# A change to a kernel

A Trainium2 kernel in Tile for eight cores. Each change is traced through the code before it is run; then its result is given, and at the end why.

## The inputs

From the reference program:

~~~python
kernel_name = 'mk_xattn_seq_d1_seqx_r4_edb9d5'
~~~

The reference program's inputs, by name, type and shape, before any split over the cores:

~~~text
x: bfloat16 [8, 256, 256]
ctx_1024: bfloat16 [8, 256, 256]
mask_BxSxS2_fk0: bfloat16 [8, 256, 256]
L0_xattn_Wq: bfloat16 [256, 256]
L0_xattn_bq: bfloat16 [256]
L0_xattn_Wk: bfloat16 [256, 256]
L0_xattn_bk: bfloat16 [256]
L0_xattn_Wv: bfloat16 [256, 256]
L0_xattn_bv: bfloat16 [256]
L0_xattn_Wo: bfloat16 [256, 256]
L0_xattn_bo: bfloat16 [256]
L0_xattn_Wg: bfloat16 [256, 256]
L0_xattn_bg: bfloat16 [256]
L0_xattn_W1: bfloat16 [1024, 256]
L0_xattn_b1: bfloat16 [1024]
L0_xattn_W2: bfloat16 [256, 1024]
L0_xattn_b2: bfloat16 [256]
L0_xattn_g1: bfloat16 [256]
L0_xattn_be1: bfloat16 [256]
L0_xattn_g2: bfloat16 [256]
L0_xattn_be2: bfloat16 [256]
~~~

## The kernel

This version passes the check below.

~~~python
from contextlib import ExitStack
import concourse.bass as bass
import concourse.tile as tile
from concourse import mybir
from concourse.masks import make_identity
from concourse.libnrt import CoreAddress, get_dma_mask_from_physical
from concourse.replica_groups import logical_to_physical_core_id
F32 = mybir.dt.float32
BF = mybir.dt.bfloat16
ACT = mybir.ActivationFunctionType
ALU = mybir.AluOpType
ENG = mybir.EngineType
PFX = "L0_xattn_"
GROUPS = [list(range(8))]
LOW, MIN_RC, MAX_RC = 1.0e-34, 1.0e-34, 1.0e33
SHIFT = -74.0
def mask_to_rank0(rank):
    return get_dma_mask_from_physical(logical_to_physical_core_id(rank, 0), logical_to_physical_core_id(0, 0))
def input_shard_spec():
    b = (("core_a", "core_b", "hbm"), None, None)
    return {"x": b, "ctx_1024": b, "mask_BxSxS2_fk0": b}
def kernel(tc, ins, outs):
    nc = tc.nc
    out = outs[0]
    W = {k: ins[PFX + k] for k in ("Wq", "bq", "Wk", "bk", "Wv", "bv", "Wo", "bo", "Wg", "bg", "W1", "b1", "W2", "b2", "g1", "be1", "g2", "be2")}
    with ExitStack() as st:
        cp = st.enter_context(tc.sbuf_pool(name="const", bufs=1))
        wk = st.enter_context(tc.sbuf_pool(name="work", bufs=2))
        pp = st.enter_context(tc.sbuf_pool(name="pexp", bufs=4))
        ps = st.enter_context(tc.psum_pool(name="ps", bufs=1))
        res = cp.tile([128, 2, 256], BF, name="res")
        with tc.manual_schedule(engines={ENG.Pool, ENG.PE, ENG.Activation, ENG.DVE}):
            last, good, redo = compute(nc, tc, ins, W, cp, wk, pp, ps, res)
        tc.hold_ready_signals(GROUPS, behind=last.ins)
        res2 = cp.tile([128, 2, 256], BF, name="res2")
        ok = nc.values_load(good[0:1, 0:1], min_val=0, max_val=1)
        with tc.If(ok < 1):
            redo(res2)
        fine = nc.values_load(good[0:1, 0:1], engines=(ENG.Pool, ENG.SP), min_val=0, max_val=1)
        with tc.If(fine < 1):
            nc.sync.dma_start(out=res[:], in_=res2[:])
        every = [cp.tile([128, 8, 256], BF, name=f"every{s}") for s in range(2)]
        n_inc = sum(bin(mask_to_rank0(r)).count("1") for r in range(1, 8))
        with tc.collective(replica_groups=GROUPS, shared_outs=[e[:] for e in every], sems=2) as cc:
            for arm in tc.SwitchCoreId([ENG.Pool, ENG.SP], n=512):
                rank = arm.logical % 8
                if rank == 0:
                    cc.wait_entry_barrier(synchronizes=[e[:] for e in every])
                    nc.sync.dma_start(out=out[0].rearrange("(s p) d -> p s d", p=128), in_=res[:])
                    for s in range(2):
                        cc.wait_inc(cc.sems[s], n_inc, acquire=[every[s][:]])
                        nc.sync.dma_start(out=out[1:8, s * 128:(s + 1) * 128, :].rearrange("b p d -> p b d"), in_=every[s][:, 1:8, :])
                else:
                    base = arm.logical - rank
                    tp = logical_to_physical_core_id(base, arm.node_id_4)
                    tgt = CoreAddress.from_physical(tp)
                    for s in range(2):
                        cc.remote_dma(every[s][:, rank, :], res[:, s, :], remote_sem=cc.sems[s], pid=tgt.pnc, routing_id=tgt.rid,
                                      dma_engine_mask=get_dma_mask_from_physical(arm.pa.phys, tp))
def compute(nc, tc, ins, W, cp, wk, pp, ps, res):
    V, A, P, T = nc.vector, nc.scalar, nc.gpsimd, nc.tensor
    mm = T.matmul
    x_sb = cp.tile([128, 2, 256], BF, name="x_sb")
    nc.sync.dma_start(out=x_sb[:, 0, :], in_=ins["x"][0, :128, :])
    A.dma_start(out=x_sb[:, 1, :], in_=ins["x"][0, 128:, :])
    m_sb = cp.tile([128, 2, 256], BF, name="m_sb")
    nc.sync.dma_start(out=m_sb[:], in_=ins["mask_BxSxS2_fk0"][0].rearrange("(s p) t -> p s t", p=128))
    A.preload_act_table_set("natural_log_exp_and_others")
    WT = {}
    for n, src, kk, oo in (("Wq", W["Wq"][:, :], 2, 256), ("Wk", W["Wk"][:, :], 2, 256), ("Wv", W["Wv"][:, :], 2, 256), ("Wo", W["Wo"][:, :], 2, 256),
                           ("ctx", ins["ctx_1024"][0], 2, 256), ("Wg", W["Wg"][:, :], 2, 256), ("W1", W["W1"][:, :], 2, 1024)):
        WT[n] = cp.tile([128, kk, oo], BF, name=n + "T")
        nc.sync.dma_start_transpose(out=WT[n][:], in_=src)
    count = [0]
    def bank(i, shape, dt, name):
        count[0] += 1
        return ps.tile(shape, dt, name=f"{name}_{count[0]}", offset=int(2048 * i))
    z = cp.tile([128, 128], BF, name="z")
    V.memset(z[:], 0.0)
    def keep_busy(*widths, b=0):
        wps = bank(b, [128, 4, 128], F32, "wps")
        for w in widths:
            mm(wps[:, :w, :], lhsT=z[:], rhs=z[:, None, :].to_broadcast([128, w, 128]), start=True, stop=True)
    keep_busy(4, 4, 4, 4, 4, 4, 2)
    iot = cp.tile([128, 8], mybir.dt.int32, name="iot")
    P.iota(iot[:], pattern=[[-16, 8]], base=0, channel_multiplier=1)
    par = [cp.tile([6 + 6 * g, 128], BF, name=f"par{g}") for g in range(2)]
    bt = cp.tile([128, 1792], BF, name="bt")
    V.memset(bt[:], 0.0)
    BO = {"bv": 0, "bo": 256, "b2": 512, "b1": 768}
    rows = {"g1": (0, 0), "be1": (0, 2), "bq": (0, 4), "g2": (1, 0), "be2": (1, 2), "b1": (1, 4)}
    def load_par(n):
        g, r = rows[n]
        P.dma_start(out=par[g][r:r + W[n].shape[0] // 128, :], in_=W[n][:].rearrange("(k p) -> k p", p=128))
    def load_bias(n):
        P.dma_start(out=bt[0:1, BO[n]:BO[n] + W[n].shape[0]], in_=W[n][:].rearrange("(o d) -> o d", o=1))
    for n in ("g1", "be1", "bq"):
        load_par(n)
    ident = cp.tile([128, 128], BF, name="ident")
    make_identity(nc, ident[:])
    va = cp.tile([128, 2, 16, 17], BF, name="va")
    low = cp.tile([128, 8, 17], BF, name="low")
    def pool_loads(names):
        for n in names:
            if n == "bg":
                P.dma_start(out=bt[1:2, 256:512], in_=W["bg"][:].rearrange("(o d) -> o d", o=1))
            elif n in rows:
                load_par(n)
            else:
                load_bias(n)
    def pool_constants():
        P.memset(va[:, :, :, 16:17], 1.0)
        P.memset(low[:], 0.0)
        P.memset(low[0:1, :, 16:17], LOW)
    pool_loads(("bv",))
    pm = cp.tile([128, 8], F32, name="pm")
    ge = cp.tile([128, 8], F32, name="ge")
    V.tensor_scalar(ge[:], iot[:], 0, None, op0=ALU.is_ge)
    V.tensor_scalar(pm[:], iot[:], 15, None, op0=ALU.is_le)
    V.tensor_tensor(pm[:], pm[:], ge[:], op=ALU.mult)
    par2 = cp.tile([128, 2], F32, name="par2")
    V.tensor_reduce(par2[:], pm[:].rearrange("p (g e) -> p e g", e=2), axis=mybir.AxisListType.X, op=ALU.add)
    c_neg1e9 = cp.tile([128, 1], F32, name="c_neg1e9")
    V.memset(c_neg1e9[:], -1.0e9)
    c_eps = cp.tile([128, 1], F32, name="c_eps")
    V.memset(c_eps[:], 1e-5)
    ones = cp.tile([128, 128], BF, name="ones")
    V.memset(ones[:], 1.0)
    sel2 = cp.tile([128, 128], BF, name="sel2")
    def bias(ps, n):
        mm(ps, lhsT=sel2[:], rhs=bt[:, BO[n]:BO[n] + 256], start=True, stop=False)
    def biasT(ps, n, o, first):
        mm(ps, lhsT=bt[:, BO[n] + o:BO[n] + o + 128], rhs=sel2[:, :ps.shape[-1]], start=first, stop=False)
    mv = cp.tile([128, 2, 2], F32, name="mv1")
    st1 = cp.tile([128, 2, 6], F32, name="st1")
    rstd1 = cp.tile([128, 2, 1], F32, name="rstd1")
    def ln1_stats(s):
        V.bn_stats(st1[:, s, :], x_sb[:, s, :])
    def ln1_aggr(s):
        V.bn_aggr(mv[:, s, :], st1[:, s, :])
        A.activation(rstd1[:, s, :], mv[:, s, 1:2], ACT.Ln, bias=c_eps[:], scale=1.0)
    def ln1_exp(s):
        A.activation(rstd1[:, s, :], rstd1[:, s, :], ACT.Exp, scale=-0.5)
    mneg = cp.tile([128, 2, 256], BF, name="mneg")
    ln1_stats(0)
    V.tensor_scalar(sel2[:], iot[:, 0:1].to_broadcast([128, 128]), 1, None, op0=ALU.is_le)
    ln1_aggr(0)
    ln1_exp(0)
    ln1_stats(1)
    ln1_aggr(1)
    V.tensor_scalar(mneg[:], m_sb[:], -1.0, 4.0e9, op0=ALU.add, op1=ALU.mult)
    pool_loads(("bo", "bg", "g2", "be2", "b1"))
    for n in ("b1", "b2"):
        nc.sync.dma_start(out=bt[0:1, BO[n]:BO[n] + W[n].shape[0]], in_=W[n][:].rearrange("(o d) -> o d", o=1))
    WT["W2"] = cp.tile([128, 8, 256], BF, name="W2T")
    nc.sync.dma_start_transpose(out=WT["W2"][:], in_=W["W2"][:, :])
    pool_constants()
    wT = cp.tile([128, 2, 256], BF, name="wT")
    mT_ps = bank(4, [128, 2, 256], BF, "mT_ps")
    def turn_mask(q):
        for t in range(2):
            T.transpose(mT_ps[:, t, q * 128:(q + 1) * 128], m_sb[:, q, t * 128:(t + 1) * 128], ident[:])
    turn_mask(0)
    w0 = cp.tile([128, 2], BF, name="w0")
    A.activation(w0[:], mT_ps[:, :, 0], ACT.Exp, bias=c_neg1e9[:], scale=1.0e9)
    ln1_exp(1)
    prm = [cp.tile([128, 6 + 6 * g], F32, name=f"prm{g}") for g in range(2)]
    pps = [None, None]
    def tr_prm(g):
        n = par[g].shape[0]
        pps[g] = bank(5 - g, [128, n], BF, "pps")
        T.transpose(pps[g][:], par[g][:], ident[:n, :n])
    def make_prm(g):
        if g == 0:
            A.activation(prm[g][:], pps[g][:], ACT.Identity)
        else:
            V.tensor_copy(prm[g][:], pps[g][:])
    def col(n, i):
        g, r = rows[n]
        return prm[g][:, r + i:r + i + 1]
    keep_busy(2)
    tr_prm(0)
    xh = cp.tile([128, 2, 256], BF, name="xh")
    psT = [[bank(6 - 4 * s + k, [128, 128], BF, "psT") for k in range(2)] for s in range(2)]
    xnT = cp.tile([128, 2, 256], BF, name="xnT")
    kT = cp.tile([128, 2, 256], BF, name="kT")
    qm = cp.tile([128, 2, 2, 256], BF, name="qm")
    def ln1(s):
        V.tensor_scalar(xh[:, s, :], x_sb[:, s, :], mv[:, s, 0:1], rstd1[:, s, :], op0=ALU.subtract, op1=ALU.mult)
    def ln1_turn(s):
        for k in range(2):
            T.transpose(psT[s][k][:], xh[:, s, k * 128:(k + 1) * 128], ident[:])
    def ln1_evac(s):
        A.activation(xnT[:, 0, s * 128:(s + 1) * 128], psT[s][0][:], ACT.Identity, bias=col("be1", 0), scale=col("g1", 0))
        V.tensor_scalar(xnT[:, 1, s * 128:(s + 1) * 128], psT[s][1][:], col("g1", 1), col("be1", 1), op0=ALU.mult, op1=ALU.add)
    def proj(o, n, m, ss=slice(0, 256)):
        for k in range(2):
            mm(o, lhsT=WT[n][:, k, m * 128:(m + 1) * 128], rhs=xnT[:, k, ss], start=(k == 0), stop=(k == 1))
    def proj_k(o, m, ss=slice(0, 256), start=True, stop=False):
        for k in range(2):
            mm(o, lhsT=WT["Wk"][:, k, m * 128:(m + 1) * 128], rhs=xnT[:, k, ss], start=start and k == 0, stop=stop and k == 1)
    def mean_off(o, m, start=False, stop=True):
        for k in range(2):
            mm(o, lhsT=WT["Wk"][:, k, m * 128:(m + 1) * 128], rhs=xm[:, k:k + 1].to_broadcast([128, o.shape[-1]]),
               start=start and k == 0, stop=stop and k == 1)
    zs = bank(0, [128, 1], F32, "zs")
    xs = bank(1, [128, 2], F32, "xs")
    rz = cp.tile([128, 1], F32, name="rz")
    xg = cp.tile([128, 2], F32, name="xg")
    xm = cp.tile([128, 2], BF, name="xm")
    ln1(0)
    ln1_turn(0)
    V.tensor_scalar(w0[:], w0[:], 1.0e-6, None, op0=ALU.max)
    for t in range(2):
        mm(zs[:], lhsT=ones[:], rhs=w0[:, t:t + 1], start=(t == 0), stop=(t == 1))
    ln1(1)
    for k in range(2):
        for t in range(2):
            mm(xs[:, k:k + 1], lhsT=xh[:, t, k * 128:(k + 1) * 128], rhs=w0[:, t:t + 1], start=(t == 0), stop=(t == 1))
    ln1_turn(1)
    turn_mask(1)
    make_prm(0)
    V.reciprocal(rz[:], zs[:])
    ln1_evac(0)
    V.scalar_tensor_tensor(xg[:], xs[:], rz[:], prm[0][:, 0:2], op0=ALU.mult, op1=ALU.mult)
    ln1_evac(1)
    V.scalar_tensor_tensor(xm[:], xg[:], -1.0, prm[0][:, 2:4], op0=ALU.mult, op1=ALU.subtract)
    A.activation(wT[:, :, 0:128], mT_ps[:, :, 0:128], ACT.Exp, bias=c_neg1e9[:], scale=1.0e9)
    q00 = bank(0, [128, 128], F32, "q")
    q1 = bank(7, [128, 256], F32, "q")
    k0 = [bank((5, 1)[t], [128, 128], F32, "k") for t in range(2)]
    k1 = bank(6, [128, 256], F32, "k")
    proj(q00[:], "Wq", 0, slice(0, 128))
    def make_qm(m, q, s0, n):
        V.scalar_tensor_tensor(qm[:, m, :, s0:s0 + n], q[:, None, :].to_broadcast([128, 2, n]), col("bq", m),
                               par2[:, :, None].to_broadcast([128, 2, n]), op0=ALU.add, op1=ALU.mult)
    make_qm(0, q00, 0, 128)
    proj_k(k0[0][:], 0, slice(0, 128))
    proj_k(k0[1][:], 0, slice(128, 256))
    for t in range(2):
        mean_off(k0[t][:], 0)
    proj(q1[:], "Wq", 1)
    proj_k(k1[:], 1)
    vps = bank(7, [128, 2, 256], F32, "v_")
    def make_v(t):
        bias(vps[:, t, :], "bv")
        for k in range(2):
            mm(vps[:, t, :], lhsT=xnT[:, k, t * 128:(t + 1) * 128], rhs=WT["Wv"][:, k, :], start=False, stop=(k == 1))
    A.activation(kT[:, 0, 0:128], k0[0][:], ACT.Identity)
    V.tensor_copy(kT[:, 0, 128:256], k0[1][:])
    A.activation(wT[:, :, 128:256], mT_ps[:, :, 128:256], ACT.Exp, bias=c_neg1e9[:], scale=1.0e9)
    make_qm(1, q1, 0, 256)
    scs, pvs, pw = {}, {}, {}
    ON_PE = (1, 3, 7)
    SPLIT = {7: (5, 7)}
    PAIR = (2, 0, 2, 5, 0, 2, 0)
    def scores(*pieces):
        for c, i in pieces:
            scs.setdefault(c, [None, None])
            if c in SPLIT:
                scs[c][i] = bank(SPLIT[c][i], [128, 2, 2, 128], F32, "sc")[:]
            elif i == 0:
                sc = bank(PAIR[c], [128, 2, 2, 2, 128], F32, "sc")
                scs[c] = [sc[:, 0], sc[:, 1], sc]
        for t in range(2):
            for c, i in pieces:
                s, m, r = c // 4, c % 4 // 2, 64 * (c % 2) + 32 * i
                mm(scs[c][i][:, t], lhsT=kT[r:r + 32, m, t * 128:(t + 1) * 128], rhs=qm[r:r + 32, m, :, s * 128:(s + 1) * 128],
                   start=c not in ON_PE or t == 0, stop=c not in ON_PE)
    def mask_on_pe(c, halves=(0, 1)):
        s = c // 4
        for i in halves:
            for t in range(2):
                mm(scs[c][i][:, t], lhsT=mneg[:, s, t * 128:(t + 1) * 128], rhs=ident[:, None, :].to_broadcast([128, 2, 128]),
                   start=False, stop=(t == 1))
    def fill(s, n):
        for _ in range(n):
            mm(X[s]["pr"][:], lhsT=z[:], rhs=x_sb[:, s, :], start=False, stop=False)
    def expo(c):
        pw[c] = pp.tile([128, 2, 4, 128], BF, name="p")
        if c in SPLIT:
            for i in range(2):
                A.activation(pw[c][:, :, 2 * i:2 * i + 2], scs[c][i], ACT.Exp, bias=SHIFT, scale=0.25)
        else:
            A.activation(pw[c][:].rearrange("p t (i e) s -> p i t (e s)", i=2), scs[c][2][:].rearrange("p i t e s -> p i t (e s)"),
                         ACT.Exp, bias=SHIFT, scale=0.25)
    masked = {}
    def mul(c, ts=slice(0, 2), eng=V, js=slice(0, 4)):
        if c not in masked:
            masked[c] = pp.tile([128, 2, 4, 128], BF, name="pw")
        w, s = masked[c], c // 4
        return eng.tensor_tensor(w[:, ts, js], pw[c][:, ts, js], wT[:, ts, None, s * 128:(s + 1) * 128].to_broadcast(
            [128, ts.stop - ts.start, js.stop - js.start, 128]), op=ALU.mult)
    def pv0(s, half):
        t = bank(((7, 6), (2, 0))[s][half], [128, 8, 17], F32, "pv")
        mm(t[:], lhsT=sel2[:], rhs=low[:], start=True, stop=False)
        pvs[s, half] = t[:]
    def pvm(c, js=range(4), ts=(0, 1), end=True):
        s, c4 = c // 4, c % 4
        p = masked.get(c, pw[c])
        for j in js:
            for t in ts:
                h = 4 * c4 + j
                last = end and j == 3 and t == 1 and c4 % 2 == 1
                mm(pvs[s, h // 8][:, h % 8, :], lhsT=p[:, t, j, :], rhs=va[:, t, h, :], start=False, stop=last)
    X = [{}, {}]
    def pre(s, half):
        ss = slice(s * 128, (s + 1) * 128)
        if half == 0:
            X[s]["pr"] = bank(4 - s, [128, 256], F32, "pr")
            bias(X[s]["pr"][:], "bo")
            mm(X[s]["pr"][:], lhsT=ident[:], rhs=x_sb[:, s, :], start=False, stop=False)
        else:
            for k in range(2):
                mm(X[s]["pr"][:], lhsT=WT["ctx"][:, k, ss], rhs=WT["Wg"][:, k, :], start=False, stop=False)
    def norm(s, halves=(0, 1), between=lambda: None):
        if 0 in halves:
            X[s]["o"] = wk.tile([128, 16, 16], BF, name="o")
            X[s]["rc"] = wk.tile([128, 16, 1], F32, name="rc")
        o, rc = X[s]["o"], X[s]["rc"]
        pieces = [(slice(8 * i, 8 * i + 8), pvs[s, i]) for i in halves]
        for hs, pv in pieces:
            V.reciprocal(rc[:, hs], pv[:, :, 16:17])
            between()
            V.tensor_tensor(o[:, hs], pv[:, :, 0:16], rc[:, hs].to_broadcast([128, hs.stop - hs.start, 16]), op=ALU.mult)
    def oT(s, ks=(0, 1)):
        if 0 in ks:
            X[s]["oT_ps"] = [None, None]
            X[s]["oT"] = wk.tile([128, 2, 128], BF, name="oT")
            if s == 0:
                X[s]["oT_both"] = bank(6, [128, 2, 128], BF, "oT_ps")
        of = X[s]["o"][:].rearrange("p h d -> p (h d)")
        for k in ks:
            X[s]["oT_ps"][k] = X[s]["oT_both"][:, k, :] if s == 0 else bank((2, 0)[k], [128, 128], BF, "oT_ps")[:]
            T.transpose(X[s]["oT_ps"][k], of[:, k * 128:(k + 1) * 128], ident[:])
    def oT_evac(s, ks=(0, 1)):
        if s == 0:
            V.tensor_copy(X[s]["oT"][:], X[s]["oT_both"][:])
            return
        for k in ks:
            if k == 0:
                A.activation(X[s]["oT"][:, k], X[s]["oT_ps"][k], ACT.Identity)
            else:
                V.tensor_copy(X[s]["oT"][:, k], X[s]["oT_ps"][k])
    def wo(s, ks=(0, 1)):
        for k in ks:
            mm(X[s]["pr"][:], lhsT=X[s]["oT"][:, k, :], rhs=WT["Wo"][:, k, :], start=False, stop=(k == 1))
    def stats(s):
        st6 = X[s]["st6"] = wk.tile([128, 6], F32, name="st6")
        V.bn_stats(st6[:], X[s]["pr"][:])
    def aggr(s):
        X[s]["mv"] = wk.tile([128, 2], F32, name="mv2")
        V.bn_aggr(X[s]["mv"][:], X[s]["st6"][:])
    def rstd(s):
        r = X[s]["rstd"] = wk.tile([128, 1], F32, name="rstd")
        A.activation(r[:], X[s]["mv"][:, 1:2], ACT.Ln, bias=c_eps[:], scale=1.0)
        A.activation(r[:], r[:], ACT.Exp, scale=-0.5)
    def center(s):
        t = X[s]["t2c"] = wk.tile([128, 256], BF, name="t2c")
        if s == 0:
            nm = wk.tile([128, 1], F32, name="nm")
            P.tensor_scalar(nm[:], X[s]["mv"][:, 0:1], -1.0, None, op0=ALU.mult)
            A.activation(t[:], X[s]["pr"][:], ACT.Identity, bias=nm[:], scale=1.0)
        else:
            for k in range(2):
                kc = slice(k * 128, (k + 1) * 128)
                V.tensor_scalar(t[:, kc], X[s]["pr"][:, kc], X[s]["mv"][:, 0:1], None, op0=ALU.subtract)
    def diag(s):
        d = X[s]["dg"] = wk.tile([128, 128], BF, name="dg")
        V.tensor_scalar(d[:], ident[:], X[s]["rstd"][:], None, op0=ALU.mult)
    def lT(s):
        X[s]["lT_ps"] = [None, None]
        for k in range(2):
            X[s]["lT_ps"][k] = bank((7, 5)[k], [128, 128], F32, "lT")[:]
            mm(X[s]["lT_ps"][k], lhsT=X[s]["t2c"][:, k * 128:(k + 1) * 128], rhs=X[s]["dg"][:], start=True, stop=True)
    def lT_evac(s):
        l = X[s]["lT"] = [wk.tile([128, 128], BF, name=f"lTs{k}") for k in range(2)]
        A.activation(l[0][:], X[s]["lT_ps"][0], ACT.Identity, bias=col("be2", 0), scale=col("g2", 0))
        V.tensor_scalar(l[1][:], X[s]["lT_ps"][1], col("g2", 1), col("be2", 1), op0=ALU.mult, op1=ALU.add)
    PIECES = [(b, range(2 * i, 2 * i + 2)) for i, b in enumerate((6, 1, 2, 0))], [(b, range(f, f + 1)) for f, b in enumerate((6, 1, 2, 0, 7, 5, 6, 1))]
    def hidden(s, i):
        if i == 0:
            X[s]["hp"], X[s]["hT"] = {}, {}
        b, fs = PIECES[s][i]
        X[s]["hp"][i] = bank(b, [128, len(fs), 128], F32, "hp")[:]
        X[s]["hT"][i] = wk.tile([128, len(fs), 128], BF, name=f"hT{s}_{i}")
    def ffn1_bias(s, i):
        hidden(s, i)
        for j, f in enumerate(PIECES[s][i][1]):
            biasT(X[s]["hp"][i][:, j, :], "b1", f * 128, j == 0)
    def ffn1(s, i, ks=(0, 1)):
        if s == 1:
            hidden(s, i)
        fs = PIECES[s][i][1]
        for j, f in enumerate(fs):
            for k in ks:
                mm(X[s]["hp"][i][:, j, :], lhsT=WT["W1"][:, k, f * 128:(f + 1) * 128], rhs=X[s]["lT"][k][:],
                   start=(s == 1 and k == 0), stop=(k == 1 and f == fs[-1]))
    def relu(s, i, on_act):
        h, t = X[s]["hp"][i], X[s]["hT"][i]
        b1 = col("b1", i)
        if s == 0 and on_act:
            A.activation(t[:], h, ACT.Relu)
        elif s == 0:
            V.tensor_scalar(t[:], h, 0.0, None, op0=ALU.max)
        elif on_act:
            A.activation(t[:, 0, :], h[:, 0, :], ACT.Relu, bias=b1, scale=1.0)
        else:
            V.tensor_scalar(t[:, 0, :], h[:, 0, :], b1, 0.0, op0=ALU.add, op1=ALU.max)
    def ffn2_bias(s):
        mm(X[s]["pr"][:], lhsT=sel2[:], rhs=bt[:, BO["b2"]:BO["b2"] + 256], start=False, stop=False, skip_group_check=True)
    def ffn2(s, i, last=False):
        for j, f in enumerate(PIECES[s][i][1]):
            mm(X[s]["pr"][:], lhsT=X[s]["hT"][i][:, j, :], rhs=WT["W2"][:, f, :], start=False,
               stop=(last and f == PIECES[s][i][1][-1]), skip_group_check=True)
    def final(s, res=res):
        A.activation(res[:, s, :], X[s]["pr"][:], ACT.Identity)
    off = cp.tile([128, 2, 16], BF, name="off")
    good = cp.tile([1, 1], mybir.dt.int32, name="good")
    def check(s):
        r = X[s]["rc"][:].rearrange("p h o -> p (h o)")
        c = wk.tile([128, 16], F32, name="clamped")
        P.tensor_scalar(c[:], r, MIN_RC, MAX_RC, op0=ALU.max, op1=ALU.min)
        return P.tensor_tensor(off[:, s, :], c[:], r, op=ALU.subtract)
    def verdict():
        n = bank(5, [128, 32], F32, "n")
        mm(n[:], lhsT=ones[:], rhs=off[:].rearrange("p s h -> p (s h)"), start=True, stop=True)
        tot = wk.tile([1, 1], F32, name="tot")
        def decide():
            V.tensor_reduce(tot[:], n[0:1, :], axis=mybir.AxisListType.X, op=ALU.add)
            P.tensor_scalar(good[:], tot[:], 0.0, None, op0=ALU.is_equal)
        return decide
    def redo(res2):
        bk = wk.tile([2, 128], BF, name="bk")
        nc.sync.dma_start(out=bk[:], in_=W["bk"][:].rearrange("(k p) -> k p", p=128))
        bps = bank(0, [128, 2], BF, "bps")
        T.transpose(bps[:], bk[:], ident[:2, :2])
        bkc = wk.tile([128, 2], F32, name="bkc")
        V.tensor_copy(bkc[:], bps[:])
        kf = wk.tile([128, 2, 256], BF, name="kf")
        for m in range(2):
            k_ = bank(1 + m, [128, 256], F32, "kf")
            for k in range(2):
                mm(k_[:], lhsT=WT["Wk"][:, k, m * 128:(m + 1) * 128], rhs=xnT[:, k, :], start=(k == 0), stop=(k == 1))
            V.tensor_scalar(kf[:, m, :], k_[:], bkc[:, m:m + 1], None, op0=ALU.add)
        for s in range(2):
            pv = bank(7, [128, 16, 17], F32, "pv")
            pvs[s, 0], pvs[s, 1] = pv[:, 0:8], pv[:, 8:16]
            for c in range(4):
                sc = bank(2 * (c % 2), [128, 4, 256], F32, "scx")
                for j in range(4):
                    h = 4 * c + j
                    mm(sc[:, j, :], lhsT=qm[h % 8 // 2 * 32:h % 8 // 2 * 32 + 32, h // 8, h % 2, s * 128:(s + 1) * 128],
                       rhs=kf[h % 8 // 2 * 32:h % 8 // 2 * 32 + 32, h // 8, :], start=(j % 2 == 0), stop=False)
                for j in range(4):
                    mm(sc[:, j, :], lhsT=ident[:], rhs=mneg[:, s, :], start=False, stop=(j % 2 == 1))
                nmax = wk.tile([128, 4], F32, name="nmax")
                V.tensor_reduce(nmax[:], sc[:], axis=mybir.AxisListType.X, op=ALU.max)
                V.tensor_scalar(nmax[:], nmax[:], -0.25, None, op0=ALU.mult)
                p = wk.tile([128, 4, 256], BF, name="pf")
                pT_ps = bank(4 + c % 2, [128, 2, 4, 128], BF, "pT")
                for j in range(4):
                    A.activation(p[:, j, :], sc[:, j, :], ACT.Exp, bias=nmax[:, j:j + 1], scale=0.25)
                    for t in range(2):
                        T.transpose(pT_ps[:, t, j, :], p[:, j, t * 128:(t + 1) * 128], ident[:])
                pw[0] = wk.tile([128, 2, 4, 128], BF, name="pTs")
                V.tensor_copy(pw[0][:], pT_ps[:])
                for j in range(4):
                    h = 4 * c + j
                    for t in range(2):
                        mm(pv[:, h, :], lhsT=pw[0][:, t, j, :], rhs=va[:, t, h, :], start=(h == 0 and t == 0), stop=(h == 15 and t == 1))
            rest(s, res2)
    def rest(s, res2):
        X[s] = {}
        norm(s)
        pre(s, 0)
        pre(s, 1)
        oT(s)
        oT_evac(s)
        wo(s)
        stats(s)
        aggr(s)
        rstd(s)
        center(s)
        diag(s)
        lT(s)
        lT_evac(s)
        for i in range(len(PIECES[s])):
            if s == 0:
                ffn1_bias(s, i)
            ffn1(s, i)
            relu(s, i, True)
        ffn2_bias(s)
        for i in range(len(PIECES[s])):
            ffn2(s, i, i == len(PIECES[s]) - 1)
        final(s, res2)
    T0, T1 = slice(0, 1), slice(1, 2)
    scores((0, 0), (0, 1))
    expo(0)
    scores((1, 0), (1, 1))
    mean_off(k1[:], 1)
    q01 = bank(4, [128, 128], F32, "q")
    proj(q01[:], "Wq", 0, slice(128, 256))
    mask_on_pe(1)
    expo(1)
    V.tensor_copy(kT[:, 1, :], k1[:])
    make_qm(0, q01, 128, 128)
    make_v(0)
    scores((2, 0), (2, 1), (3, 0), (3, 1))
    expo(2)
    mul(0, T1, P)
    mul(0, T0)
    tr_prm(1)
    make_prm(1)
    make_v(1)
    V.tensor_copy(va[:, :, :, 0:16], vps[:].rearrange("p t (h d) -> p t h d", d=16))
    mask_on_pe(3)
    expo(3)
    pre(0, 0)
    scores((4, 0), (4, 1))
    expo(4)
    pv0(0, 0)
    pvm(0)
    pvm(1)
    mul(2)
    norm(0, (0,))
    scores((5, 0), (5, 1))
    expo(5)
    pv0(0, 1)
    pvm(2)
    pvm(3)
    norm(0, (1,))
    pre(0, 1)
    mul(4, T1, P)
    mul(4, T0)
    scores((6, 0), (6, 1), (7, 0), (7, 1))
    expo(6)
    oT(0)
    oT_evac(0)
    mask_on_pe(7)
    expo(7)
    wo(0)
    mul(5)
    stats(0)
    mul(6, T1, P, slice(2, 4))
    mul(6, T0)
    aggr(0)
    mul(6, T1, V, slice(0, 2))
    pv0(1, 0)
    pvm(4)
    pre(1, 0)
    pvm(5)
    ffn1_bias(0, 0)
    pv0(1, 1)
    pvm(6, ts=(0,))
    pvm(7, (0, 1))
    pvm(6, ts=(1,))
    rstd(0)
    center(0)
    check(0)
    norm(1, (0,))
    pvm(7, (2, 3))
    pre(1, 1)
    oT(1, (0,))
    oT_evac(1, (0,))
    norm(1, (1,), between=lambda: diag(0))
    last = check(1)
    ffn1_bias(0, 1)
    lT(0)
    oT(1, (1,))
    oT_evac(1, (1,))
    lT_evac(0)
    ffn1_bias(0, 2)
    ffn2_bias(0)
    wo(1)
    ffn1(0, 0, (0,))
    ffn1(0, 1, (0,))
    decide = verdict()
    stats(1)
    aggr(1)
    decide()
    ffn1(0, 0, (1,))
    relu(0, 0, True)
    rstd(1)
    ffn1(0, 1, (1,))
    center(1)
    relu(0, 1, True)
    ffn1_bias(0, 3)
    ffn1(0, 2)
    diag(1)
    relu(0, 2, False)
    ffn1(0, 3)
    relu(0, 3, True)
    ffn2(0, 0)
    ffn2_bias(1)
    lT(1)
    lT_evac(1)
    ffn2(0, 1)
    ffn2(0, 3)
    ffn2(0, 2, True)
    final(0)
    for i in range(8):
        ffn1(1, i)
        relu(1, i, i % 2 == 1)
    for i in range(8):
        ffn2(1, i, i == 7)
    final(1)
    return last, good, redo
~~~

## The check

Each version is built for the chip and then run in the instruction-level simulator with its race detector on. The run must end, and the outputs must be finite and agree with the reference within bounds. A version can fail by a data race, a semaphore race, a deadlock, NaN or inf, wrong values, a read of memory that it has not written, or a refusal by the build. The simulator fills memory that was never written with NaN and refuses most reads of bytes that still belong to an earlier tile. Tile gives a tile its slot at its first write; tiles of one tag take their slots in the order in which the code first writes them, while other ready work may be reordered; a deadlock over slots is found when the kernel is built.

## Change 1, to the kernel above

~~~diff
--- before.py
+++ after.py
@@ -64,8 +64,8 @@
     nc.sync.dma_start(out=x_sb[:, 0, :], in_=ins["x"][0, :128, :])
     A.dma_start(out=x_sb[:, 1, :], in_=ins["x"][0, 128:, :])
     m_sb = cp.tile([128, 2, 256], BF, name="m_sb")
-    nc.sync.dma_start(out=m_sb[:], in_=ins["mask_BxSxS2_fk0"][0].rearrange("(s p) t -> p s t", p=128))
     A.preload_act_table_set("natural_log_exp_and_others")
+    A.dma_start(out=m_sb[:], in_=ins["mask_BxSxS2_fk0"][0].rearrange("(s p) t -> p s t", p=128))
     WT = {}
     for n, src, kk, oo in (("Wq", W["Wq"][:, :], 2, 256), ("Wk", W["Wk"][:, :], 2, 256), ("Wv", W["Wv"][:, :], 2, 256), ("Wo", W["Wo"][:, :], 2, 256),
                            ("ctx", ins["ctx_1024"][0], 2, 256), ("Wg", W["Wg"][:, :], 2, 256), ("W1", W["W1"][:, :], 2, 1024)):
@@ -84,11 +84,11 @@
     keep_busy(4, 4, 4, 4, 4, 4, 2)
     iot = cp.tile([128, 8], mybir.dt.int32, name="iot")
     P.iota(iot[:], pattern=[[-16, 8]], base=0, channel_multiplier=1)
-    par = [cp.tile([6 + 6 * g, 128], BF, name=f"par{g}") for g in range(2)]
+    par = [cp.tile([n, 128], BF, name=f"par{g}") for g, n in enumerate((4, 12, 2))]
     bt = cp.tile([128, 1792], BF, name="bt")
     V.memset(bt[:], 0.0)
     BO = {"bv": 0, "bo": 256, "b2": 512, "b1": 768}
-    rows = {"g1": (0, 0), "be1": (0, 2), "bq": (0, 4), "g2": (1, 0), "be2": (1, 2), "b1": (1, 4)}
+    rows = {"g1": (0, 0), "be1": (0, 2), "bq": (2, 0), "g2": (1, 0), "be2": (1, 2), "b1": (1, 4)}
     def load_par(n):
         g, r = rows[n]
         P.dma_start(out=par[g][r:r + W[n].shape[0] // 128, :], in_=W[n][:].rearrange("(k p) -> k p", p=128))
@@ -126,6 +126,8 @@
     V.memset(c_eps[:], 1e-5)
     ones = cp.tile([128, 128], BF, name="ones")
     V.memset(ones[:], 1.0)
+    over = cp.tile([128, 1], BF, name="over")
+    V.memset(over[:], -1.0 / 128)
     sel2 = cp.tile([128, 128], BF, name="sel2")
     def bias(ps, n):
         mm(ps, lhsT=sel2[:], rhs=bt[:, BO[n]:BO[n] + 256], start=True, stop=False)
@@ -156,25 +158,23 @@
     nc.sync.dma_start_transpose(out=WT["W2"][:], in_=W["W2"][:, :])
     pool_constants()
     wT = cp.tile([128, 2, 256], BF, name="wT")
-    mT_ps = bank(4, [128, 2, 256], BF, "mT_ps")
+    mq_ps = bank(4, [128, 514], BF, "mq_ps")
+    mT_ps = mq_ps[:, 0:512].rearrange("p (t s) -> p t s", t=2)
     def turn_mask(q):
         for t in range(2):
             T.transpose(mT_ps[:, t, q * 128:(q + 1) * 128], m_sb[:, q, t * 128:(t + 1) * 128], ident[:])
-    turn_mask(0)
-    w0 = cp.tile([128, 2], BF, name="w0")
-    A.activation(w0[:], mT_ps[:, :, 0], ACT.Exp, bias=c_neg1e9[:], scale=1.0e9)
     ln1_exp(1)
-    prm = [cp.tile([128, 6 + 6 * g], F32, name=f"prm{g}") for g in range(2)]
-    pps = [None, None]
+    prm = [cp.tile([128, par[g].shape[0]], F32, name=f"prm{g}") for g in range(3)]
+    pps = [None, None, None]
     def tr_prm(g):
         n = par[g].shape[0]
-        pps[g] = bank(5 - g, [128, n], BF, "pps")
-        T.transpose(pps[g][:], par[g][:], ident[:n, :n])
+        pps[g] = mq_ps[:, 512:514] if g == 2 else bank(5 - g, [128, n], BF, "pps")[:]
+        T.transpose(pps[g], par[g][:], ident[:n, :n])
     def make_prm(g):
         if g == 0:
-            A.activation(prm[g][:], pps[g][:], ACT.Identity)
+            A.activation(prm[g][:], pps[g], ACT.Identity)
         else:
-            V.tensor_copy(prm[g][:], pps[g][:])
+            V.tensor_copy(prm[g][:], pps[g])
     def col(n, i):
         g, r = rows[n]
         return prm[g][:, r + i:r + i + 1]
@@ -186,13 +186,16 @@
     kT = cp.tile([128, 2, 256], BF, name="kT")
     qm = cp.tile([128, 2, 2, 256], BF, name="qm")
     def ln1(s):
-        V.tensor_scalar(xh[:, s, :], x_sb[:, s, :], mv[:, s, 0:1], rstd1[:, s, :], op0=ALU.subtract, op1=ALU.mult)
+        for kc in (slice(0, 128), slice(128, 256)):
+            V.tensor_scalar(xh[:, s, kc], x_sb[:, s, kc], mv[:, s, 0:1], rstd1[:, s, :], op0=ALU.subtract, op1=ALU.mult)
     def ln1_turn(s):
         for k in range(2):
             T.transpose(psT[s][k][:], xh[:, s, k * 128:(k + 1) * 128], ident[:])
-    def ln1_evac(s):
-        A.activation(xnT[:, 0, s * 128:(s + 1) * 128], psT[s][0][:], ACT.Identity, bias=col("be1", 0), scale=col("g1", 0))
-        V.tensor_scalar(xnT[:, 1, s * 128:(s + 1) * 128], psT[s][1][:], col("g1", 1), col("be1", 1), op0=ALU.mult, op1=ALU.add)
+    def ln1_evac(s, k):
+        if k == 0:
+            A.activation(xnT[:, 0, s * 128:(s + 1) * 128], psT[s][0][:], ACT.Identity, bias=col("be1", 0), scale=col("g1", 0))
+        else:
+            V.tensor_scalar(xnT[:, 1, s * 128:(s + 1) * 128], psT[s][1][:], col("g1", 1), col("be1", 1), op0=ALU.mult, op1=ALU.add)
     def proj(o, n, m, ss=slice(0, 256)):
         for k in range(2):
             mm(o, lhsT=WT[n][:, k, m * 128:(m + 1) * 128], rhs=xnT[:, k, ss], start=(k == 0), stop=(k == 1))
@@ -203,28 +206,24 @@
         for k in range(2):
             mm(o, lhsT=WT["Wk"][:, k, m * 128:(m + 1) * 128], rhs=xm[:, k:k + 1].to_broadcast([128, o.shape[-1]]),
                start=start and k == 0, stop=stop and k == 1)
-    zs = bank(0, [128, 1], F32, "zs")
     xs = bank(1, [128, 2], F32, "xs")
-    rz = cp.tile([128, 1], F32, name="rz")
-    xg = cp.tile([128, 2], F32, name="xg")
     xm = cp.tile([128, 2], BF, name="xm")
     ln1(0)
     ln1_turn(0)
-    V.tensor_scalar(w0[:], w0[:], 1.0e-6, None, op0=ALU.max)
-    for t in range(2):
-        mm(zs[:], lhsT=ones[:], rhs=w0[:, t:t + 1], start=(t == 0), stop=(t == 1))
+    for k in range(2):
+        mm(xs[:, k:k + 1], lhsT=xh[:, 0, k * 128:(k + 1) * 128], rhs=over[:], start=True, stop=True)
     ln1(1)
+    ln1_turn(1)
+    turn_mask(0)
+    make_prm(0)
+    ln1_evac(0, 0)
+    ln1_evac(0, 1)
     for k in range(2):
-        for t in range(2):
-            mm(xs[:, k:k + 1], lhsT=xh[:, t, k * 128:(k + 1) * 128], rhs=w0[:, t:t + 1], start=(t == 0), stop=(t == 1))
-    ln1_turn(1)
-    turn_mask(1)
-    make_prm(0)
-    V.reciprocal(rz[:], zs[:])
-    ln1_evac(0)
-    V.scalar_tensor_tensor(xg[:], xs[:], rz[:], prm[0][:, 0:2], op0=ALU.mult, op1=ALU.mult)
-    ln1_evac(1)
-    V.scalar_tensor_tensor(xm[:], xg[:], -1.0, prm[0][:, 2:4], op0=ALU.mult, op1=ALU.subtract)
+        V.tensor_scalar(xm[:, k:k + 1], xs[:, k:k + 1], col("g1", k), col("be1", k), op0=ALU.mult, op1=ALU.subtract)
+    ln1_evac(1, 0)
+    ln1_evac(1, 1)
+    tr_prm(2)
+    make_prm(2)
     A.activation(wT[:, :, 0:128], mT_ps[:, :, 0:128], ACT.Exp, bias=c_neg1e9[:], scale=1.0e9)
     q00 = bank(0, [128, 128], F32, "q")
     q1 = bank(7, [128, 256], F32, "q")
@@ -235,12 +234,13 @@
         V.scalar_tensor_tensor(qm[:, m, :, s0:s0 + n], q[:, None, :].to_broadcast([128, 2, n]), col("bq", m),
                                par2[:, :, None].to_broadcast([128, 2, n]), op0=ALU.add, op1=ALU.mult)
     make_qm(0, q00, 0, 128)
-    proj_k(k0[0][:], 0, slice(0, 128))
-    proj_k(k0[1][:], 0, slice(128, 256))
     for t in range(2):
+        proj_k(k0[t][:], 0, slice(t * 128, (t + 1) * 128))
         mean_off(k0[t][:], 0)
+    turn_mask(1)
     proj(q1[:], "Wq", 1)
     proj_k(k1[:], 1)
+    mean_off(k1[:], 1)
     vps = bank(7, [128, 2, 256], F32, "v_")
     def make_v(t):
         bias(vps[:, t, :], "bv")
@@ -278,7 +278,11 @@
             mm(X[s]["pr"][:], lhsT=z[:], rhs=x_sb[:, s, :], start=False, stop=False)
     def expo(c):
         pw[c] = pp.tile([128, 2, 4, 128], BF, name="p")
-        if c in SPLIT:
+        if c == 0:
+            for t in range(2):
+                A.activation(pw[c][:, t].rearrange("p (i e) s -> p i (e s)", i=2), scs[c][2][:, :, t].rearrange("p i e s -> p i (e s)"),
+                             ACT.Exp, bias=SHIFT, scale=0.25)
+        elif c in SPLIT:
             for i in range(2):
                 A.activation(pw[c][:, :, 2 * i:2 * i + 2], scs[c][i], ACT.Exp, bias=SHIFT, scale=0.25)
         else:
@@ -498,7 +502,6 @@
     scores((0, 0), (0, 1))
     expo(0)
     scores((1, 0), (1, 1))
-    mean_off(k1[:], 1)
     q01 = bank(4, [128, 128], F32, "q")
     proj(q01[:], "Wq", 0, slice(128, 256))
     mask_on_pe(1)
~~~

### Trace

1. Hunks in the diff's order.
   - `m_sb` load moves from the SP queue to the ACT queue, after the table preload.
   - `par` becomes three tiles of 4, 12 and 2 rows; `bq` goes to `(2, 0)`.
   - New `over` [128, 1] BF holds -1/128.
   - `mT_ps` becomes a view of `mq_ps` [128, 514] BF in bank 4; columns 512:514 hold the transposed `bq`. The early `turn_mask(0)` and `w0` go. `prm` and `pps` get three entries.
   - `ln1` writes `xh` in two halves; `ln1_evac` takes `k`.
   - `zs`, `rz` and `xg` go. `xs` (bank 1) is now made from `over` and the first 128 rows, and `xm` straight from `xs`.
   - The `proj_k`/`mean_off` order changes for `k0`; `turn_mask(1)` moves after them; `mean_off(k1)` moves up.
   - `expo(0)` becomes two activations, one per `t`.

2. Mask load. Readers of `m_sb` are `mneg` on DVE and `turn_mask` on PE, both later in the code and tracked through the tile. SP and ACT may both issue ordinary DMAs. The transposing DMAs all stay on `nc.sync`, so there is still one transposing stream; the Trainium skill's DMA page says that a transpose next to ordinary DMAs needs nothing. Closed.

3. Parameter tiles. `g1` writes `par[0]` rows 0:2, `be1` rows 2:4, which fills 4 rows. `bq` writes `par[2]` rows 0:2, which fills 2. `par[1]` keeps 2+2+8 = 12. `tr_prm(0)` uses `ident[:4, :4]`, and `tr_prm(2)` uses `ident[:2, :2]`. `col("bq", m)` reads `prm[2][:, m]`, written by `make_prm(2)` before `make_qm(0, ...)` on DVE. `col("g1")` and `col("be1")` read columns 0..3 of `prm[0]`. All indices are in range, and `pps[g]` is an AP in every arm, matching the dropped `[:]`.

4. Bank 4. 514 × 2 = 1028 bytes, inside 2048. Does the `bq` transpose land correctly? Its output starts at byte 1024, a word boundary, and has two 2-byte elements, so one aligned pair. The PSUM page says such a transpose never accumulates and clears only bits, not data, so the mask columns survive it. `turn_mask` writes 128-element runs, even and aligned.

5. Could ACT and DVE collide in bank 4, when `make_prm(2)` reads 512:514 and the first `wT` exponential reads half of 0:512? Both read one tile, and Tile serializes any same-bank pair of two engines within a tensor. The same tracking makes `turn_mask(1)` wait for both reads. Does that wait make a cycle?
   - PE: `ln1_turn(1)`, `turn_mask(0)`, `tr_prm(2)`, `q00`, `k0` work, `turn_mask(1)`, `q1`, `k1`.
   - ACT: `make_prm(0)`, `ln1_evac(0, 0)`, `ln1_evac(1, 0)`, `wT` first half, `kT`, `wT` second half.
   - DVE: `ln1_evac(0, 1)`, two `xm` ops, `ln1_evac(1, 1)`, `make_prm(2)`, `make_qm`.

   Everything `turn_mask(1)` needs depends only on PE work before it. `q01` takes bank 4 after the second `wT` read, which precedes `expo(0)` on ACT. No cycle.

6. Other banks. Bank 0: `wps` from `keep_busy(2)`, then `q00`, with `zs` gone. Bank 1: `xs`, read by both `xm` ops, then `k0[1]`; the `xm` ops stand before any `k0` matmul that needs `xm`. Bank 5: `pps[0]`, read by `make_prm(0)`, then `k0[0]`. Banks 6 and 7: `psT[0]`, then `k1` and `q1`. Banks 2 and 3: `psT[1]`, then the scores of `c = 0`. Each earlier tile's last reader precedes the next writer without a circular wait.

7. `xs` accumulation. Each column gets one matmul with `start=True, stop=True`. The second clears bank bits but not column 0's data, and nothing accumulates afterwards. Operands are `xh[:, 0, ...]` [128, 128] and `over` [128, 1], both BF; `over` is memset beforehand.

8. Sign of `xm`. Formerly `xg * -1 - be1`, which is -(mean·g1 + be1). Now `xs = -mean`, and `xs * g1 - be1` is the same form. One PSUM input with pointer scalars from SBUF is legal on VectorE.

9. Does changing the mean change the answer? `mean_off` subtracts one vector from every key, so a query's scores all move by one constant, which softmax cancels. Averaging only rows 0..127, unmasked, is still one constant. The range may differ: `SHIFT` is -74 and `MAX_RC` 1e33, so a row sum below about exp(-76) is flagged. A query with few open keys could now be flagged where the `w0` weighting protected it, notably query 0. Then `check` gives a nonzero `off`, `good` becomes 0, and `redo` recomputes with the full `Wk`, `bk` and a row maximum. Just inside the bound, `LOW` = 1e-34 can add up to about a tenth of the sum; that needs a nearly empty row. The mask's contents and weight scales are not printed.

10. Would `redo` still work? It reads `xnT`, `qm`, `mneg`, `va` and `prm[1]`; none changed meaning. `qm` still includes `bq`.

11. `k0` and `k1` groups. For each bank, `proj_k` opens with `start` at k = 0, then `mean_off` closes with `stop=True`. For `k1` the close now comes before `make_v`, and `kT[:, 1, :]` is copied later. All four matmuls occur once.

12. `expo(0)`. `scs[0][2]` is [128, 2, 2, 2, 128]; `[:, :, t]` gives p, i, e, s, and the output `pw[0][:, t]` is p, (i e), s. Both become [128, 2, 256], and t = 0, 1 cover all 1024 values. Could ACT read t = 0 while PE still writes t = 1 in the same bank? Both are one tile, and the t = 1 matmuls precede in code, so bank-level tracking orders them. `mul(0, T1, P)` and `mul(0, T0)` follow both writes.

13. `ln1` halves: [0, 128) and [128, 256) cover the row; `ln1_turn` reads each half under the tile's tracking.

14. Weighing. No certain fault appears. The riskiest new access is the `bq` transpose sharing bank 4 with mask reads, closed by the single `mq_ps` tile and its bank tracking. The value risk is the weaker centring, which `check` and `redo` cover. The forecast is that the version passes.

Verdict before the run: it passes the check (chance of passing: 82 in 100).

### Result

The version deadlocked.

~~~text
concourse.bass_interp.DeadlockException: Deadlock detected!
Tile par2_162 (needed by I-163, InstTensorReduce from kernel.py::122) is waiting for a slot of tag 'par2' (without tag= or offset=, a tile's tag is its name) of pool 'const' (bufs=1); all of that tag's slots are held by par2_143.
If the tiles on a line above must be live at the same time, raise bufs= for their tag or give some of them another tag.
Core 0, ins I-165, InstMemset from kernel.py::124 deadlocked waiting for instruction I-163, InstTensorReduce from kernel.py::122 to start in instruction I-165
Core 0, ins I-167, InstMemset from kernel.py::126 deadlocked waiting for instruction I-165, InstMemset from kernel.py::124 to start in instruction I-167
Core 0, ins I-169, InstMemset from kernel.py::128 deadlocked waiting for instruction I-167, InstMemset from kernel.py::126 to start in instruction I-169
Core 0, ins I-171, InstMemset from kernel.py::130 deadlocked waiting for instruction I-169, InstMemset from kernel.py::128 to start in instruction I-171
Core 0, ins I-177, InstBNStats from kernel.py::140 deadlocked waiting for instruction I-171, InstMemset from kernel.py::130 to start in instruction I-177
Core 0, ins I-178, InstTensorScalarPtr from kernel.py::148 deadlocked waiting for instruction I-177, InstBNStats from kernel.py::140 to start in instruction I-178
Core 0, ins I-179, InstBNStatsAggregate from kernel.py::142 deadlocked waiting for instruction I-177, InstBNStats from kernel.py::140 to complete in instruction I-179
Core 0, ins I-179, InstBNStatsAggregate from kernel.py::142 deadlocked waiting for instruction I-178, InstTensorScalarPtr from kernel.py::148 to start in instruction I-179
Core 0, ins I-180, InstActivation from kernel.py::143 deadlocked waiting for instruction I-179, InstBNStatsAggregate from kernel.py::142 to complete in instruction I-180
Core 0, ins I-180, InstActivation from kernel.py::143 deadlocked waiting for instruction I-167, InstMemset
~~~

## Trying a fix

The message says that tile par2_162, needed by the InstTensorReduce of line 122, waits for the one slot of tag 'par2' in pool 'const' (bufs=1), which par2_143 holds. Without `tag=` or `offset=`, a tile's tag is its name. The rewritten line par = [cp.tile([n, 128], BF, name=f"par{g}") for g, n in enumerate((4, 12, 2))] now names its third tile par2, and the selector tile is declared par2 = cp.tile([128, 2], F32, name="par2"). The old list stopped at par1. The bq tile takes the slot with load_par("bq"), and tr_prm(2) reads it late; the reduce comes before that on DVE, and the statistics, transposes and evacuations that precede tr_prm(2) need DVE. So the slot cannot come free. Both tiles must be live together, so a repair has to give one its own tag. Renaming the list's prefix touches only that line; prm0 to prm2 clash with no printed name.

~~~diff
--- before.py
+++ after.py
@@ -85,5 +85,5 @@
     iot = cp.tile([128, 8], mybir.dt.int32, name="iot")
     P.iota(iot[:], pattern=[[-16, 8]], base=0, channel_multiplier=1)
-    par = [cp.tile([n, 128], BF, name=f"par{g}") for g, n in enumerate((4, 12, 2))]
+    par = [cp.tile([n, 128], BF, name=f"parrow{g}") for g, n in enumerate((4, 12, 2))]
     bt = cp.tile([128, 1792], BF, name="bt")
     V.memset(bt[:], 0.0)
~~~

With tags parrow0 to parrow2, the reduce finds the slot of par2 free and DVE goes on. The separate slots cost 256 bytes per partition at most, small beside SBUF. What the deadlock hid remains open: the bq transpose into the mask's PSUM bank, the bank order around turn_mask(1), and the centring on the plain mean of 128 rows, whose range check and redo should cover weak rows. Chance of passing: 83 in 100.

The patched version passed the check.

The run confirms that separate tags cure the deadlock, with every hunk of the change kept and no order added; the patched version was not run on a chip. The try's "a repair has to give one its own tag" is too strong: the message also offers raising `bufs=` for the shared tag. The pass does not prove any single hunk, such as the bank 4 transpose or the new centring, by itself.

## Why change 1 failed

Without `tag=` or `offset=`, a tile's tag is its name, and tiles of one tag share the slots of their pool; the message states the rule. A slot is released only after its tile's last access, read or write. Before the change, `range(2)` in the list of parameter tiles gave only `par0` and `par1`, so the selector had its name, and with it its slot, to itself.

On a chip. The build stops while the instructions are being ordered, so no program exists and nothing reaches a chip.

The trace in hindsight. Step 3 stopped short, though what it says of rows and indices holds. It counted rows ("`bq` writes `par[2]` rows 0:2, which fills 2") and closed on "All indices are in range", without evaluating the name `f"par{g}"` at g = 2. It treated the list index as the tile's identity and assumed that the new tile was distinct.

Step 5 asked about a cycle, but only over bank 4 and only from `ln1_turn(1)` on; its "No cycle" did not cover SBUF slots, and the DVE queue was stuck earlier. Step 14's "No certain fault appears" is false, since the clash of names was certain from the printed lines.

Step 9 raised the weaker centring as a value risk. The patched version keeps that centring and passed, so it is no fault in this check.

To carry over. When a change adds tiles through a formatted name or lengthens such a loop, expand every name and compare it with the other names in the same pool; with `bufs=1`, two tiles of one name must not need to be live together.
